# A change to a kernel

A Trainium2 kernel in raw Bass. Each change is traced through the code before it is run; then its result is given, and at the end why.

## The kernel

This version passes the check below. Parts that the changes do not touch are left out, as marked.

~~~python
from contextlib import ExitStack
import concourse.bass as bass
from concourse import mybir
F32 = mybir.dt.float32
BF16 = mybir.dt.bfloat16
I16 = mybir.dt.int16
ALU = mybir.AluOpType
ACT = mybir.ActivationFunctionType
AX = mybir.AxisListType
P = 128
B, S, H = 4, 256, 256
SC = 1601
IC = H // P
NT = B * S // P
TB = S // P
D = 128
G = 8
HPG = 2
NQ = TB * HPG
KT = (SC + P - 1) // P
TAIL = SC - (KT - 1) * P
NGB = G * B
WCOLS = 2 * HPG * D + 4 * D
CQ, CQX, CK, CV, CKX = 0, 256, 512, 640, 768
STAGE = 2 * IC * SC + 4 * IC * S
FF, NE = 128, 8
EH = NE // 2
NH1, D1 = 32, 8
HQ, R = NH1 // 4, 4 * D1
VC = 16
NBITS = 4
# ... lines 32 to 34 left out
ROUND_INT = 1.5 * 2.0 ** 23
NCH = 2 * G * HPG
WIDE = 8 * H
THREE = ((0, 0), (0, 1), (1, 0))
COLS = ["ln_w", "ln_b", "s_q", "s_qx", "s_k", "s_v"]
DCOLS = ["qln_w", "qln_b", "qxln_w", "qxln_b", "kln_w", "kln_b", "kxln_w", "kxln_b"]
SCAL = ["wq", "wqx", "wk", "wv", "pw", "pin", "gx0", "gx1", "gf0", "gf1", "scale", "bscale"]
KINDS = (("q", "wq", CQ, 256), ("qx", "wqx", CQX, 256), ("k", "wk", CK, 128), ("v", "wv", CV, 128))
SEMS = """
pe_end act_end dve_end pool_end sp_end
x_in const_in w_in0 w_in1 ctx_in0 ctx_in1 w_out0 w_out1 ctx_out0 ctx_out1 xq_out0 xq_out1 row_out
ident_zero ident_done mhalf_done rsm_made gate_tanh consts_ready
ln_stats ln_aggr ln_eps ln_rs ln_out xw_turned xw_done
w_hi w_lo_dve w_lo_pool ctx_hi ctx_lo_dve ctx_lo_pool
xq_scaled xq_clip xq_exp xq_mag xq_add xq_done
ld0 ld1 rsm_in0 rsm_in1
pa_full kn_full v_hi v_lo st_done mv_done rs_eps rs_pow nm_raw nm_done normed tk_full k_hi k_t32 k_lo
bank_full mx_part negmax exp_x exp_s tp_full p_hi p_lo tv_done sum_read pv_free clipped y_exp y_mag y_add yq_done
ty_full ty_done fill_done
wp_in0 wp_in1 wp_hi wp_lo proj_done proj_added
fw_in fw_tanh fw_coef fw_step fw_bias
ffn_in ln2_turned ln2_hi ln2_lo ln2_x32 gate_full gate_exp rank_done route_step
up_full f_tanh f_mid f_act f_gate f_turned g_hi g_lo down_full f_added
l1w_in l1w_hi l1w_lo l1_zero l1_eps6 l1_ld0 l1_ld1
xst_done xmv_done xrs_eps xrs_done xn_done xt_full xT_hi xT_lo
l1_pa l1_kn l1_sq l1_ss l1_rr0 l1_rr l1_sqrt l1_rec l1_v l1_hd l1_s0 stack_up stk_full qk_done
l1_s l1_exp l1_pv l1_os l1_ot l1_den l1_att l1_x
last_full last_mul last_add out_done
""".split()
class Mem:
    pass
def beside(j):
    return j % 3 == 1
def tb_turns():
    order = [("k", c) for c in range(10)]
    def step(it, n):
        if it < NGB and n % 2 and n // 2 >= 2:
            order.append(("k", 10 * it + n // 2 - 2))
    for n in range(4 * NGB):
        it, q = n // 4, n % 4
        last = n - 1
        for g in range(2):
            if last >= 0:
                order.append(("p", 4 * last + g))
        step(it + 1, 6 * q)
        step(it + 1, 6 * q + 1)
        step(it + 1, 6 * q + 2)
        for g in range(2, 4):
            if last >= 0:
                order.append(("p", 4 * last + g))
        step(it + 1, 6 * q + 3)
        step(it + 1, 6 * q + 4)
        if q == 1 and it:
            order.append(("y", it - 1))
        step(it + 1, 6 * q + 5)
    order += [("p", 4 * (4 * NGB - 1) + g) for g in range(4)] + [("y", NGB - 1)]
    turns = {}
    for i, user in enumerate(order):
        turns[user] = (i % 2, order[i - 2] if i >= 2 else None)
    return turns
TB_TURN = tb_turns()
def stage_begin(e, s, n):
    e.wait_ge(s["pe_end"], n)
    e.wait_ge(s["act_end"], n)
    e.wait_ge(s["dve_end"], n)
    e.wait_ge(s["pool_end"], n)
    e.wait_ge(s["sp_end"], n)
def build(nc, A, out):
    m = Mem()
    whole = ExitStack()
    with whole:
        s = {n: whole.enter_context(nc.semaphore(n)) for n in SEMS}
        m.A, m.out = A, out
        m.w_split = nc.dram_tensor("w_split", (G, P, 2 * IC * WCOLS), BF16, kind="Internal").ap()
        m.stage_d = nc.dram_tensor("stage_d", (B, P, STAGE), BF16, kind="Internal").ap()
        m.rsm_d = nc.dram_tensor("rsm_d", (P, 2 * G * HPG), F32, kind="Internal").ap()
# ... lines 111 to 117 left out
def allocate(nc, m, whole):
    def sb(ctx, name, shape, dt):
        return ctx.enter_context(nc.sbuf_tensor(name, shape, dt))
    def ps(name, shape, dt):
        return whole.enter_context(nc.psum_tensor(name, shape, dt))
    m.x = sb(whole, "x", [P, NT, H], F32)
    m.ident = sb(whole, "ident", [P, P], F32)
    m.identb = sb(whole, "identb", [P, P], BF16)
    m.mhalf = sb(whole, "mhalf", [P, 64], F32)
    m.cols = sb(whole, "cols", [P, len(COLS) * IC], F32)
# ... lines 128 to 135 left out
    m.score = ps("score", [P, 4 * 512], F32)
    m.tb = [ps("tb0", [P, 512], F32), ps("tb1", [P, 512], F32)]
    m.pv = ps("pv", [P, 512], F32)
    m.pa = ps("pa", [P, 512], F32)
    with ExitStack() as attn:
        m.catq = sb(attn, "catq", [P, NGB * 2 * NQ * P], BF16)
        with ExitStack() as c:
            m.smc = sb(c, "smc", [P, 2 * G * HPG], F32)
# ... lines 144 to 156 left out
        with ExitStack() as c:
            m.rsm = [sb(c, f"rsm{i}", [P, 2 * HPG * D], F32) for i in range(2)]
            m.stage = [sb(c, f"stage{i}", [P, STAGE], BF16) for i in range(2)]
            m.wsb = [sb(c, f"wsb{i}", [P, 2, IC, WCOLS], BF16) for i in range(2)]
            m.QT = [sb(c, f"QT{i}", [P, 2, 2, NQ * P], BF16) for i in range(2)]
            m.KS = [sb(c, f"KS{i}", [P, 2, S], BF16) for i in range(2)]
            m.VS = [sb(c, f"VS{i}", [P, 2, TB, D], BF16) for i in range(2)]
            m.KX = [sb(c, f"KX{i}", [P, 2, SC], BF16) for i in range(2)]
            m.VX = [sb(c, f"VX{i}", [P, 2, KT, D], BF16) for i in range(2)]
            m.P32 = [sb(c, f"P32_{i}", [P, SC + S], F32) for i in range(2)]
            m.PT = [sb(c, f"PT{i}", [P, 2, 512], BF16) for i in range(2)]
            m.kn = [sb(c, f"kn{i}", [P, 512], F32) for i in range(3)]
            m.t32 = [sb(c, f"t32_{i}", [P, 512], F32) for i in range(2)]
            m.ast = [sb(c, f"a_st{i}", [P, 4, 6], F32) for i in range(3)]
            m.amv = [sb(c, f"a_mv{i}", [P, 4, 2], F32) for i in range(3)]
            m.ars = [sb(c, f"a_rs{i}", [P, 4], F32) for i in range(3)]
            m.anm = [sb(c, f"a_nm{i}", [P, 4], F32) for i in range(3)]
            m.mxp = [sb(c, f"mxp{i}", [P, 2], F32) for i in range(2)]
            m.nmx = [sb(c, f"nmx{i}", [P, 2], F32) for i in range(2)]
            m.sums = [sb(c, f"sums{i}", [P, 2], F32) for i in range(2)]
            m.rsum = [sb(c, f"rsum{i}", [P, 2], F32) for i in range(2)]
            m.yq = sb(c, "yq", [P, 2, NQ, P], BF16)
            m.ye = sb(c, "ye", [P, 2, P], BF16)
            m.ym = sb(c, "ym", [P, 2, P], F32)
            m.yt = sb(c, "yt", [P, 2, P], F32)
        with ExitStack() as c:
            m.raw = [sb(c, f"raw{i}", [P, WIDE], F32) for i in range(2)]
            m.wp = sb(c, "wp", [P, 2, NCH * H], BF16)
            m.w13 = sb(c, "w13", [P, 2, 2, IC, NE * FF], BF16)
            m.w2 = sb(c, "w2", [P, 2, NE, H], BF16)
            m.b_pb = sb(c, "b_pb", [P, H, NBITS], F32)
            m.b_nb = sb(c, "b_nb", [P, H, NBITS], F32)
            m.b_bits = sb(c, "b_bits", [P, 3, NBITS], F32)
            m.b_w32 = sb(c, "b_w32", [P, IC, H], F32)
            m.b_coef = sb(c, "b_coef", [P, NBITS], F32)
            m.wg = sb(c, "wg", [P, IC, NE], F32)
            m.brow = sb(c, "brow", [P, NE], F32)
            m.f_xn = sb(c, "f_xn", [P, NT, H], F32)
            m.f_xT = sb(c, "f_xT", [P, 2, IC, NT * P], BF16)
            m.f_x32 = sb(c, "f_x32", [P, IC, NT * P], F32)
# ... lines 197 to 226 left out
def col(m, n, ic):
    at = COLS.index(n) * IC + ic
    return m.cols[:, at:at + 1]
def dcol(m, n):
    return m.dcols[:, DCOLS.index(n):DCOLS.index(n) + 1]
def sc(m, n):
    return m.scal[:, SCAL.index(n):SCAL.index(n) + 1]
def flat(t):
    return t.rearrange("p a b -> p (a b)")
def sp_prologue(e, m, s):
    A = m.A
# ... lines 238 to 242 left out
    def load_weights(g):
        p = g % 2
        if g >= 2:
            e.wait_ge(s["w_hi"], 10 * (g - 1))
            e.wait_ge(s["w_lo_dve"], 8 * (g - 1))
            e.wait_ge(s["w_lo_pool"], 2 * (g - 1))
        e.dma_start(m.wf[p][:, :, :], A["w_all"][g]).then_inc(s[f"w_in{p}"], 16)
    def load_context(c):
        p, b, ic = c % 2, c // IC, c % IC
        if c >= 2:
            e.wait_ge(s["ctx_lo_dve"], c - 1)
            e.wait_ge(s["ctx_lo_pool"], c - 1)
        e.dma_start(m.cf[p][:, :], A["ctxT"][:, ic, b, :]).then_inc(s[f"ctx_in{p}"], 16)
# ... lines 256 to 290 left out
def pool_layernorm(e, m, s, k, eps):
    e.wait_ge(s["ln_aggr"], k + 1)
    e.tensor_scalar(m.rs[:, :], m.mv[:, :, 1], eps, None, ALU.add).then_inc(s["ln_eps"], 1)
    e.wait_ge(s["ln_eps"], k + 1)
    e.tensor_tensor(m.rs[:, :], m.rs[:, :], m.mhalf[:, 0:NT], ALU.pow).then_inc(s["ln_rs"], 1)
# ... lines 296 to 329 left out
def dve_prologue(e, m, s):
    e.wait_ge(s["ident_done"], 1)
    e.tensor_copy(m.identb[:, :], m.ident[:, :])
    e.wait_ge(s["const_in"], 64)
    e.reciprocal(m.rsmc[:, :], m.smc[:, :]).then_inc(s["rsm_made"], 1)
    e.wait_ge(s["gate_tanh"], 1)
    e.tensor_scalar(m.gate[:, 0:1], m.gate[:, 0:1], sc(m, "pw"), sc(m, "pin"), ALU.mult, ALU.mult)
    for n in range(4):
        e.tensor_scalar(m.dcols[:, n:n + 1], m.dcols[:, n:n + 1], float(D) ** -0.5, None, ALU.mult)
    for n, (kind, ws, _, _) in enumerate(KINDS):
        at = COLS.index("s_" + kind) * IC
        e.tensor_scalar(m.win[:, n * IC:(n + 1) * IC], m.cols[:, at:at + IC], sc(m, ws), None, ALU.mult)
    e.reciprocal(m.rin[:, :], m.cols[:, 2 * IC:6 * IC]).then_inc(s["consts_ready"], 1)
    e.wait_ge(s["x_in"], 16)
# ... lines 344 to 346 left out
    for ic in range(IC):
        for q in range(2):
            bank = 2 * ic + q
            e.wait_ge(s["xw_turned"], bank + 1)
            e.tensor_scalar(m.xw[:, ic, q * 512:(q + 1) * 512], m.score[:, bank * 512:(bank + 1) * 512],
                            col(m, "ln_w", ic), col(m, "ln_b", ic), ALU.mult, ALU.add).then_inc(s["xw_done"], 1)
    for g in range(G):
# ... lines 354 to 364 left out
        if g % 2 == 1:
# ... lines 366 to 369 left out
            e.wait_ge(s["xq_clip"], n + 1)
            e.tensor_scalar(m.ex[:, :, :].bitcast(I16), y[:, :, :].bitcast(I16), 0x7F80, None,
                            ALU.bitwise_and).then_inc(s["xq_exp"], 1)
            e.wait_ge(s["xq_exp"], n + 1)
# ... lines 374 to 378 left out
            e.tensor_tensor(y[:, :, :], m.y32[:, :, :], m.mag[:, :, :], ALU.subtract).then_inc(s["xq_done"], 1)
    for t in m.tb:
        e.memset(t[:, :], 0.0)
    e.drain().then_inc(s["dve_end"], 1)
# ... lines 383 to 410 left out
def pe_prologue(e, m, s):
    e.wait_ge(s["ident_done"], 1)
    e.wait_ge(s["ln_out"], 2)
    for ic in range(IC):
        for q in range(2):
            bank = 2 * ic + q
            for t in range(4):
                at = bank * 512 + t * P
                i = e.transpose(m.score[:, at:at + P], m.xn[:, 4 * q + t, ic * P:(ic + 1) * P], m.ident[:, :])
            i.then_inc(s["xw_turned"], 1)
    e.drain().then_inc(s["pe_end"], 1)
def ctx_op(m, p, part, ic, a, b):
    o = (part * IC + ic) * SC
    return m.stage[p][:, o + a:o + b]
def xq_op(m, p, kind, ic, a, b):
    o = 2 * IC * SC + (kind * IC + ic) * S
    return m.stage[p][:, o + a:o + b]
def chunk_shape(j):
    if j < 2:
        return 4, D, P
    if j == 2:
        return 2, D, P
    k2 = min(2, KT - 2 * (j - 3))
    return k2, 2 * D, (P if k2 == 2 else TAIL)
def chunk_dst(m, it, j, part):
    p = it % 2
    if j < 2:
        return m.QT[p][:, j, part, :]
    if j == 2:
        return m.KS[p][:, part, :]
    blocks, _, rows = chunk_shape(j)
    at = 2 * (j - 3) * P
    return m.KX[p][:, part, at:at + (blocks - 1) * P + rows]
def chunk_norm(j):
    return "qln" if j == 0 else "qxln" if j == 1 else "kln" if j == 2 else "kxln"
def value_src_dst(m, c, part):
    it, j = c // 10, c % 10
    p, b = it % 2, c % 3
    if j == 2:
        return m.kn[b][:, 256:512].rearrange("p (s d) -> p s d", s=2), m.VS[p][:, part, :, :]
    k2, _, rows = chunk_shape(j)
    c0 = 2 * (j - 3)
    src = m.kn[b][0:rows, 0:k2 * 256].rearrange("p (s c) -> p s c", s=k2)[:, :, D:2 * D]
    return src, m.VX[p][0:rows, part, c0:c0 + k2, :]
def wait_tb(e, s, turn):
    _, before = TB_TURN[turn]
    if before is None:
        return
    kind, n = before
    if kind == "p":
        e.wait_ge(s["p_lo"], n + 1)
    elif kind == "y":
        e.wait_ge(s["ty_done"], n + 1)
    elif beside(n % 10 + 2):
        e.wait_ge(s["k_t32"], 3 * (n // 10) + (n % 10 - 2) // 3 + 1)
    else:
        e.wait_ge(s["k_hi"], n + 1)
def sp_attention(e, m, s):
    stage_begin(e, s, 1)
    def load(it):
        p, g, b = it % 2, it // B, it % B
        if it >= 2:
            e.wait_ge(s["pa_full"], 10 * (it - 1))
        e.dma_start(m.stage[p][:, :], m.stage_d[b]).then_inc(s[f"ld{p}"], 16)
        e.dma_start(m.wsb[p][:, :, :, :].rearrange("p a b c -> p (a b c)"), m.w_split[g]).then_inc(s[f"ld{p}"], 16)
    def load_rsm(it):
        p, g = it % 2, it // B
        if it >= 2:
            e.wait_ge(s["pv_free"], 4 * (it - 1))
        e.dma_start(m.rsm[p][:, :], m.rsm_d.rearrange("(g c) f -> g (c f)", g=G)[g:g + 1, :].partition_broadcast(
            P)).then_inc(s[f"rsm_in{p}"], 16)
    load(0)
    load(1)
    load_rsm(0)
    load_rsm(1)
    load(2)
    for it in range(1, NGB):
        if it + 2 < NGB:
            load(it + 2)
        if it + 1 < NGB and it >= 1:
            load_rsm(it + 1) if it + 1 >= 2 else None
    e.sem_inc(s["sp_end"], 1)
def pool_attention(e, m, s):
    stage_begin(e, s, 1)
    def step(it, n):
        if it >= NGB or n % 2 == 0:
            return
        j = n // 2
        if j < 10:
            c = 10 * it + j
            b = c % 3
            blocks, _, rows = chunk_shape(j)
            if j >= 2:
                v = 8 * it + j - 2
                src, lo = value_src_dst(m, c, 1)
                _, hi = value_src_dst(m, c, 0)
                e.wait_ge(s["v_hi"], v + 1)
                e.tensor_tensor(lo, src, hi, ALU.subtract).then_inc(s["v_lo"], 1)
            rs, nm = m.ars[b][0:rows, 0:blocks], m.anm[b][0:rows, 0:blocks]
            e.wait_ge(s["mv_done"], c + 1)
            e.tensor_scalar(rs, m.amv[b][0:rows, 0:blocks, 1], EPS5, None, ALU.add).then_inc(s["rs_eps"], 1)
            e.wait_ge(s["rs_eps"], c + 1)
            e.tensor_tensor(rs, rs, m.mhalf[0:rows, 0:blocks], ALU.pow).then_inc(s["rs_pow"], 1)
            e.wait_ge(s["rs_pow"], c + 1)
            e.tensor_tensor(nm, m.amv[b][0:rows, 0:blocks, 0], rs, ALU.mult).then_inc(s["nm_raw"], 1)
            e.wait_ge(s["nm_raw"], c + 1)
            e.tensor_scalar(nm, nm, -1.0, None, ALU.mult).then_inc(s["nm_done"], 1)
        if j >= 2:
            c = 10 * it + j - 2
            blocks, _, rows = chunk_shape(j - 2)
            width = (blocks - 1) * P + rows
            if beside(j):
                e.wait_ge(s["k_t32"], 3 * it + (j - 4) // 3 + 1)
            else:
                e.wait_ge(s["k_hi"], c + 1)
            e.tensor_tensor(chunk_dst(m, it, j - 2, 1), m.t32[c % 2][:, 0:width], chunk_dst(m, it, j - 2, 0),
                            ALU.subtract).then_inc(s["k_lo"], 1)
    def quantise(n):
        y = m.yq[:, :, n % NQ, :]
        e.wait_ge(s["y_exp"], n + 1)
        e.tensor_scalar(m.ym[:, :, :], m.ye[:, :, :], 2.0 ** -6, ROUND_F8, ALU.max, ALU.mult).then_inc(s["y_mag"], 1)
        e.wait_ge(s["y_mag"], n + 1)
        e.tensor_tensor(m.yt[:, :, :], y, m.ym[:, :, :], ALU.add).then_inc(s["y_add"], 1)
        e.wait_ge(s["y_add"], n + 1)
        e.tensor_tensor(y, m.yt[:, :, :], m.ym[:, :, :], ALU.subtract).then_inc(s["yq_done"], 1)
    for n in range(24):
        step(0, n)
    for n in range(4 * NGB):
        it, q = n // 4, n % 4
        for r in range(6):
            step(it + 1, 6 * q + r)
        if n:
            quantise(n - 1)
    quantise(4 * NGB - 1)
    e.drain().then_inc(s["pool_end"], 1)
def dve_attention(e, m, s):
    stage_begin(e, s, 1)
    def step(it, n):
        if it >= NGB or n % 2 == 0:
            return
        j, p = n // 2, it % 2
        if j < 10:
            c = 10 * it + j
            b = c % 3
            blocks, stride, rows = chunk_shape(j)
            if beside(j):
                width = 512 if j < 3 else 256 * blocks
                e.wait_ge(s["pa_full"], c + 1)
                if c >= 3:
                    e.wait_ge(s["tk_full"], c - 2)
                    e.wait_ge(s["v_lo"], values_before(c - 2))
                e.tensor_copy(m.kn[b][0:rows, 0:width], m.pa[0:rows, 0:width]).then_inc(s["kn_full"], 1)
            e.wait_ge(s["kn_full"], c + 1)
            if j >= 2:
                src, hi = value_src_dst(m, c, 0)
                if it >= 2:
                    e.wait_ge(s["tv_done"], 16 * (it - 1))
                e.tensor_copy(hi, src).then_inc(s["v_hi"], 1)
            for i in range(blocks - 1):
                e.bn_stats(m.ast[b][0:rows, i, :], m.kn[b][0:rows, i * stride:i * stride + D])
            i = blocks - 1
            e.bn_stats(m.ast[b][0:rows, i, :], m.kn[b][0:rows, i * stride:i * stride + D]).then_inc(s["st_done"], 1)
            e.wait_ge(s["st_done"], c + 1)
            for i in range(blocks - 1):
                e.bn_aggr(m.amv[b][0:rows, i, :], m.ast[b][0:rows, i, :])
            i = blocks - 1
            e.bn_aggr(m.amv[b][0:rows, i, :], m.ast[b][0:rows, i, :]).then_inc(s["mv_done"], 1)
        if j >= 2 and beside(j):
            c = 10 * it + j - 2
            blocks, _, rows = chunk_shape(j - 2)
            width = (blocks - 1) * P + rows
            w = chunk_norm(j - 2)
            e.wait_ge(s["k_hi"], c + 1)
            if c >= 2:
                e.wait_ge(s["k_lo"], c - 1)
            e.tensor_scalar(m.t32[c % 2][:, 0:width], m.tb[TB_TURN["k", c][0]][:, 0:width], dcol(m, w + "_w"),
                            dcol(m, w + "_b"), ALU.mult, ALU.add).then_inc(s["k_t32"], 1)
    def p_lo(n, g):
        bank, pt = m.tb[TB_TURN["p", 4 * n + g][0]], m.PT[g % 2]
        w = len(GROUPS[g]) * P
        e.wait_ge(s["p_hi"], 4 * n + g + 1)
        e.tensor_tensor(pt[:, 1, 0:w], bank[:, 0:w], pt[:, 0, 0:w], ALU.subtract).then_inc(s["p_lo"], 1)
    def finish(n):
        it, q, par = n // 4, n % 4, n % 2
        p, h = it % 2, q % HPG
        e.wait_ge(s["exp_s"], n + 1)
        e.reciprocal(m.rsum[par][:, :], m.sums[par][:, :]).then_inc(s["sum_read"], 1)
        e.wait_ge(s["sum_read"], n + 1)
        e.wait_ge(s["tv_done"], 4 * n + 4)
        e.wait_ge(s[f"rsm_in{p}"], 16 * (it // 2 + 1))
        if it:
            e.wait_ge(s["ty_full"], it)
        e.scalar_tensor_tensor(m.yq[:, 0, q, :], m.pv[:, 0:P], m.rsum[par][:, 0:1], m.rsm[p][:, h * D:(h + 1) * D],
                               ALU.mult, ALU.mult)
        e.scalar_tensor_tensor(m.yq[:, 1, q, :], m.pv[:, P:2 * P], m.rsum[par][:, 1:2],
                               m.rsm[p][:, (HPG + h) * D:(HPG + h + 1) * D], ALU.mult,
                               ALU.mult).then_inc(s["pv_free"], 1)
        e.wait_ge(s["pv_free"], n + 1)
        y = m.yq[:, :, q, :]
        e.tensor_scalar(y, y, FP8_MAX, -FP8_MAX, ALU.min, ALU.max).then_inc(s["clipped"], 1)
    def quantise(n):
        e.wait_ge(s["clipped"], n + 1)
        if n:
            e.wait_ge(s["yq_done"], n)
        e.tensor_scalar(m.ye[:, :, :].bitcast(I16), m.yq[:, :, n % NQ, :].bitcast(I16), 0x7F80, None,
                        ALU.bitwise_and).then_inc(s["y_exp"], 1)
    def turn_y(it):
        e.wait_ge(s["ty_full"], it + 1)
        e.tensor_copy(m.catq[:, it * 2 * NQ * P:(it + 1) * 2 * NQ * P],
                      m.tb[TB_TURN["y", it][0]][:, :].bitcast(BF16)).then_inc(s["ty_done"], 1)
    for n in range(24):
        step(0, n)
    for n in range(4 * NGB):
        it, q, par = n // 4, n % 4, n % 2
        if n:
            p_lo(n - 1, 0)
            p_lo(n - 1, 1)
        step(it + 1, 6 * q)
        e.wait_ge(s["bank_full"], 4 * n + 2)
        e.tensor_reduce(m.mxp[par][:, 0:1], m.score[:, 0:SPLITX], AX.X, ALU.max)
        step(it + 1, 6 * q + 1)
        step(it + 1, 6 * q + 2)
        e.wait_ge(s["bank_full"], 4 * n + 4)
        if n >= 2:
            e.wait_ge(s["exp_s"], n - 1)
        e.tensor_reduce(m.nmx[par][:, 1:2], m.score[:, SELF0:SELF0 + S], AX.X, ALU.max, negate=True)
        e.tensor_reduce(m.mxp[par][:, 1:2], m.score[:, SPLITX:SC], AX.X, ALU.max).then_inc(s["mx_part"], 1)
        e.wait_ge(s["mx_part"], n + 1)
        e.tensor_reduce(m.nmx[par][:, 0:1], m.mxp[par][:, :], AX.X, ALU.max, negate=True).then_inc(s["negmax"], 1)
        if n:
            p_lo(n - 1, 2)
            p_lo(n - 1, 3)
        step(it + 1, 6 * q + 3)
        step(it + 1, 6 * q + 4)
        if q == 1 and it:
            turn_y(it - 1)
        if n:
            finish(n - 1)
        step(it + 1, 6 * q + 5)
        if n:
            quantise(n - 1)
    n = 4 * NGB - 1
    for g in range(4):
        p_lo(n, g)
    finish(n)
    quantise(n)
    turn_y(NGB - 1)
    e.drain().then_inc(s["dve_end"], 1)
def values_before(c):
    return 8 * (c // 10) + max(0, c % 10 - 2)
def act_attention(e, m, s):
    stage_begin(e, s, 1)
    def step(it, n):
        if it >= NGB:
            return
        j, p = n // 2, it % 2
        if n % 2 == 0:
            if j >= 2:
                c = 10 * it + j - 2
                b = c % 3
                blocks, stride, rows = chunk_shape(j - 2)
                e.wait_ge(s["nm_done"], c + 1)
                for i in range(blocks):
                    row = m.kn[b][0:rows, i * stride:i * stride + D]
                    a = e.activation(row, row, ACT.Identity, bias=m.anm[b][0:rows, i:i + 1],
                                     scale=m.ars[b][0:rows, i:i + 1])
                a.then_inc(s["normed"], 1)
            return
        if j < 10 and not beside(j):
            c = 10 * it + j
            b = c % 3
            blocks, _, rows = chunk_shape(j)
            width = 512 if j < 3 else 256 * blocks
            e.wait_ge(s["pa_full"], c + 1)
            if c >= 3:
                e.wait_ge(s["tk_full"], c - 2)
                e.wait_ge(s["v_lo"], values_before(c - 2))
            e.copy(m.kn[b][0:rows, 0:width], m.pa[0:rows, 0:width]).then_inc(s["kn_full"], 1)
        if j >= 2:
            c = 10 * it + j - 2
            blocks, _, rows = chunk_shape(j - 2)
            width = (blocks - 1) * P + rows
            w = chunk_norm(j - 2)
            bank = m.tb[TB_TURN["k", c][0]][:, 0:width]
            e.wait_ge(s["tk_full"], c + 1)
            if not beside(j):
                if c >= 2:
                    e.wait_ge(s["k_lo"], c - 1)
                e.activation(m.t32[c % 2][:, 0:width], bank, ACT.Identity, scale=dcol(m, w + "_w"),
                             bias=dcol(m, w + "_b"))
            if it >= 2:
                e.wait_ge(s["bank_full"], 16 * (it - 1))
            e.activation(chunk_dst(m, it, j - 2, 0), bank, ACT.Identity, scale=dcol(m, w + "_w"),
                         bias=dcol(m, w + "_b")).then_inc(s["k_hi"], 1)
    def p_hi(n, g):
        w = len(GROUPS[g]) * P
        e.wait_ge(s["tp_full"], 4 * n + g + 1)
        if 4 * n + g >= 2:
            e.wait_ge(s["tv_done"], 4 * n + g - 1)
        e.copy(m.PT[g % 2][:, 0, 0:w], m.tb[TB_TURN["p", 4 * n + g][0]][:, 0:w]).then_inc(s["p_hi"], 1)
    for n in range(24):
        step(0, n)
    for n in range(4 * NGB):
        it, q, par = n // 4, n % 4, n % 2
        if n:
            p_hi(n - 1, 0)
# ... lines 717 to 724 left out
        if n >= 2:
            e.wait_ge(s["tp_full"], 4 * (n - 1))
            e.wait_ge(s["sum_read"], n - 1)
        e.activation(m.P32[par][:, 0:SC], m.score[:, 0:SC], ACT.Exp, bias=m.nmx[par][:, 0:1],
                     accum_out=m.sums[par][:, 1:2]).then_inc(s["exp_x"], 1)
        e.activation(m.P32[par][:, SC:SC + S], m.score[:, SELF0:SELF0 + S], ACT.Exp, bias=m.nmx[par][:, 1:2],
                     accum_out=m.sums[par][:, 0:1]).then_inc(s["exp_s"], 1)
        step(it + 1, 6 * q + 3)
        step(it + 1, 6 * q + 4)
        step(it + 1, 6 * q + 5)
    for g in range(4):
        p_hi(4 * NGB - 1, g)
    e.drain().then_inc(s["act_end"], 1)
SELF0 = 3 * 512 + P
BANKS = [[(1, 0, 512, 0)], [(1, 512, 1024, 512)], [(1, 1024, 1536, 1024)], [(1, 1536, SC, 1536), (0, 0, S, SELF0)]]
SPLITX = 1024
CHUNKS = [(1, t, t * P, P if t < KT - 1 else TAIL) for t in range(KT)] + [(0, t, SC + t * P, P) for t in range(TB)]
GROUPS = [CHUNKS[0:4], CHUNKS[4:8], CHUNKS[8:12], CHUNKS[12:15]]
BANK_NEEDS = (5, 7, 9, 10)
def pe_attention(e, m, s):
    stage_begin(e, s, 1)
    def product(dst, it, kind, tt, c0, width):
        p = it % 2
        for n, (ic, part) in enumerate((i, j) for i in range(IC) for j in range(2)):
            i = e.matmul(dst, xq_op(m, p, kind, ic, tt * P, (tt + 1) * P), m.wsb[p][:, part, ic, c0:c0 + width],
                         start=(n == 0), stop=(n == 3))
        return i
    def step(it, n):
        if it >= NGB or n % 2 == 0:
            return
        j, p = n // 2, it % 2
        if j < 10:
            c = 10 * it + j
            if j == 0:
                e.wait_ge(s[f"ld{p}"], 32 * (it // 2 + 1))
            if c:
                e.wait_ge(s["kn_full"], c)
            if j < 2:
                for tt in range(TB):
                    i = product(m.pa[:, tt * 256:(tt + 1) * 256], it, j, tt, (CQ, CQX)[j], 256)
            elif j == 2:
                for tt in range(TB):
                    product(m.pa[:, tt * P:(tt + 1) * P], it, 2, tt, CK, D)
                    i = product(m.pa[:, 256 + tt * P:256 + (tt + 1) * P], it, 3, tt, CV, D)
            else:
                k2, _, rows = chunk_shape(j)
                for h in range(k2):
                    t = 2 * (j - 3) + h
                    for k, (ic, a, w) in enumerate((ic, a, w) for ic in range(IC) for a, w in THREE):
                        i = e.matmul(m.pa[0:rows, h * 256:(h + 1) * 256], ctx_op(m, p, a, ic, t * P, t * P + rows),
                                     m.wsb[p][:, w, ic, CKX:CKX + 256], start=(k == 0), stop=(k == 5))
            i.then_inc(s["pa_full"], 1)
        if j >= 2:
            c = 10 * it + j - 2
            blocks, stride, rows = chunk_shape(j - 2)
            bank, b = m.tb[TB_TURN["k", c][0]], c % 3
            e.wait_ge(s["normed"], c + 1)
            wait_tb(e, s, ("k", c))
            for i in range(blocks):
                t = e.transpose(bank[:, i * P:i * P + rows], m.kn[b][0:rows, i * stride:i * stride + D],
                                m.ident[0:rows, 0:rows])
            t.then_inc(s["tk_full"], 1)
    def scores(n, bank):
        it, q = n // 4, n % 4
        p = it % 2
        if q == 0:
            e.wait_ge(s["k_lo"], 10 * it + BANK_NEEDS[bank])
        if n:
            e.wait_ge(s["exp_s" if bank == 3 else "exp_x"], n)
        for kind, a, b, at in BANKS[bank]:
            keys = m.KX[p] if kind else m.KS[p]
            for k, (qp, kp) in enumerate(((0, 0), (0, 1), (1, 0))):
                i = e.matmul(m.score[:, at:at + b - a], m.QT[p][:, kind, qp, q * P:(q + 1) * P], keys[:, kp, a:b],
                             start=(k == 0), stop=(k == 2))
        i.then_inc(s["bank_full"], 1)
    def turn_p(n, g):
        bank = m.tb[TB_TURN["p", 4 * n + g][0]]
        if g == 0:
            e.wait_ge(s["exp_s"], n + 1)
        wait_tb(e, s, ("p", 4 * n + g))
        for k, (_, _, at, keys) in enumerate(GROUPS[g]):
            i = e.transpose(bank[0:keys, k * P:(k + 1) * P], m.P32[n % 2][:, at:at + keys], m.ident[:, :])
        i.then_inc(s["tp_full"], 1)
    def times_v(n, g):
        it = n // 4
        p = it % 2
        if g == 0:
            if n % 4 == 0:
                e.wait_ge(s["v_lo"], 8 * (it + 1))
            if n:
                e.wait_ge(s["pv_free"], n)
        e.wait_ge(s["p_lo"], 4 * n + g + 1)
        for k, (kind, t, _, keys) in enumerate(GROUPS[g]):
            V = m.VX[p] if kind else m.VS[p]
            at = P if kind else 0
            end = KT - 1 if kind else TB - 1
            for r, (a, v) in enumerate(((0, 0), (0, 1), (1, 0))):
                i = e.matmul(m.pv[:, at:at + D], m.PT[g % 2][0:keys, a, k * P:(k + 1) * P], V[0:keys, v, t, :],
                             start=(t == 0 and r == 0), stop=(t == end and r == 2))
        i.then_inc(s["tv_done"], 1)
    def turn_y(it):
        bank = m.tb[TB_TURN["y", it][0]][:, :].bitcast(BF16)
        e.wait_ge(s["yq_done"], 4 * (it + 1))
        wait_tb(e, s, ("y", it))
        for k in range(2 * NQ):
            i = e.transpose(bank[:, k * P:(k + 1) * P], m.yq[:, k // NQ, k % NQ, :], m.identb[:, :])
        i.then_inc(s["ty_full"], 1)
    for n in range(24):
        step(0, n)
    for n in range(4 * NGB):
        it, q = n // 4, n % 4
        if n:
            turn_p(n - 1, 0)
        scores(n, 0)
        if n:
            turn_p(n - 1, 1)
        scores(n, 1)
        step(it + 1, 6 * q)
        step(it + 1, 6 * q + 1)
        if n:
            times_v(n - 1, 0)
        scores(n, 2)
        scores(n, 3)
        step(it + 1, 6 * q + 2)
        if n:
            turn_p(n - 1, 2)
            times_v(n - 1, 1)
            turn_p(n - 1, 3)
        step(it + 1, 6 * q + 3)
        step(it + 1, 6 * q + 4)
        if q == 1 and it:
            turn_y(it - 1)
        if n:
            times_v(n - 1, 2)
            times_v(n - 1, 3)
        step(it + 1, 6 * q + 5)
    for g in range(4):
        turn_p(4 * NGB - 1, g)
        times_v(4 * NGB - 1, g)
    turn_y(NGB - 1)
    e.drain().then_inc(s["pe_end"], 1)
def accumulators(m):
    return [m.score[:, t * 512:t * 512 + H] for t in range(4)] + [b[:, 0:H] for b in (*m.tb, m.pv, m.pa)]
def raw_parts(m):
    A = m.A
    out = [(flat(A["wprojT"][:, c * 8:(c + 1) * 8, :]), m.wp[:, 0, c * WIDE:(c + 1) * WIDE],
            m.wp[:, 1, c * WIDE:(c + 1) * WIDE]) for c in range(NCH // 8)]
    out += [(flat(A[n]), flat(m.w13[:, i, 0, :, :]), flat(m.w13[:, i, 1, :, :])) for i, n in enumerate(("w1T", "w3T"))]
    return out + [(flat(A["w2T"]), flat(m.w2[:, 0, :, :]), flat(m.w2[:, 1, :, :]))]
def sp_middle(e, m, s):
    A = m.A
    stage_begin(e, s, 2)
    for k, (src, _, _) in enumerate(raw_parts(m)):
        if k >= 2:
            e.wait_ge(s["wp_lo"], k - 1)
        e.dma_start(m.raw[k % 2][:, :], src).then_inc(s[f"wp_in{k % 2}"], 16)
    e.wait_ge(s["wp_lo"], 7)
    e.dma_start(m.raw[0][:, :], A["pweight"].rearrange("p a b c -> p (a b c)")).then_inc(s["wp_in0"], 16)
# ... lines 883 to 889 left out
def pool_middle(e, m, s):
    stage_begin(e, s, 2)
    for k in range(NE):
        i = e.memset(m.route["rank"][:, :, k:k + 1], float(NE - k))
    i.then_inc(s["rank_done"], 1)
    pool_layernorm(e, m, s, 2, EPS5)
    e.drain().then_inc(s["pool_end"], 1)
def dve_ffn_weights(e, m, s):
    step = [0]
    def then(i):
        step[0] += 1
        i.then_inc(s["fw_step"], 1)
        e.wait_ge(s["fw_step"], step[0])
    bits, coef = m.b_bits, m.b_coef
    e.wait_ge(s["fw_coef"], 1)
    then(e.tensor_scalar(coef[:, :], coef[:, :], 1.0, None, ALU.add))
    then(e.reciprocal(coef[:, :], coef[:, :]))
    then(e.tensor_tensor(coef[:, :], coef[:, :], bits[:, 0, :], ALU.mult))
# ... lines 908 to 925 left out
def dve_router(e, m, s):
    t, mx = m.route, m.r_mx
    step = [0]
    def then(i):
        step[0] += 1
        i.then_inc(s["route_step"], 1)
        e.wait_ge(s["route_step"], step[0])
    def wide(ap):
        return ap.unsqueeze(2).broadcast_to([P, NT, NE])
    e.wait_ge(s["ffn_in"], 32)
    e.wait_ge(s["gate_exp"], 1)
    then(e.tensor_scalar(t["ex"][:, :, :], t["ex"][:, :, :], 1.0, None, ALU.add))
    then(e.reciprocal(t["sig"][:, :, :], t["ex"][:, :, :]))
    then(e.tensor_tensor(t["s1"][:, :, :], t["sig"][:, :, :], m.brow[:, :].unsqueeze(1).broadcast_to([P, NT, NE]),
# ... lines 940 to 954 left out
def dve_middle(e, m, s):
# ... lines 956 to 989 left out
    def turn(n):
        i = n % 2
        e.wait_ge(s["g_hi"], n + 1)
        e.tensor_tensor(m.f_gT[i][:, 1, :], m.tb[i][:, :], m.f_gT[i][:, 0, :], ALU.subtract).then_inc(s["g_lo"], 1)
    def down(n):
        if n % 2 == 0:
            return
        t = n // 2
        e.wait_ge(s["down_full"], n + 1)
        e.scalar_tensor_tensor(m.x[:, t, :], (m.pv, m.pa)[t % 2][:, 0:H], m.gate[:, 2:3], m.x[:, t, :], ALU.mult,
                               ALU.add).then_inc(s["f_added"], 1)
    for n in range(2 * NT + 2):
# ... lines 1002 to 1008 left out
def act_middle(e, m, s):
# ... lines 1010 to 1021 left out
    for k in range(4):
        ic, q = k // 2, k % 2
        at = slice(q * 512, (q + 1) * 512)
        bank = m.score[:, k * 512:(k + 1) * 512]
        e.wait_ge(s["ln2_turned"], k + 1)
        e.copy(m.f_xT[:, 0, ic, at], bank).then_inc(s["ln2_hi"], 1)
        e.wait_ge(s["ln2_lo"], k + 1)
        e.copy(m.f_x32[:, ic, at], bank).then_inc(s["ln2_x32"], 1)
    e.wait_ge(s["gate_full"], 1)
    e.activation(m.route["ex"][:, :, :].rearrange("p a b -> p (a b)"), m.pv[:, 0:NT * NE], ACT.Exp,
                 scale=-1.0).then_inc(s["gate_exp"], 1)
    def up(n):
        i = n % 2
        e.wait_ge(s["up_full"], 2 * n + 1)
        if n >= 2:
            e.wait_ge(s["f_gate"], n - 1)
        e.activation(m.f_th[i][:, :], m.score[:, 2 * i * 512:(2 * i + 1) * 512], ACT.Tanh,
                     scale=0.5).then_inc(s["f_tanh"], 1)
    def turn(n):
        i = n % 2
        e.wait_ge(s["f_turned"], n + 1)
        if n >= 2:
            e.wait_ge(s["down_full"], n - 1)
        e.copy(m.f_gT[i][:, 0, :], m.tb[i][:, :]).then_inc(s["g_hi"], 1)
    for n in range(2 * NT + 1):
        if n < 2 * NT:
# ... lines 1048 to 1051 left out
def pe_middle(e, m, s):
    stage_begin(e, s, 2)
    acc = accumulators(m)
    for quarter in range(NCH // 8):
        e.wait_ge(s["wp_lo"], quarter + 1)
        for t in range(NT):
            b, tt = t // TB, t % TB
            for chunk in range(8 * quarter, 8 * (quarter + 1)):
                g, x_, h = chunk // (2 * HPG), chunk // HPG % 2, chunk % HPG
                at = ((g * B + b) * 2 * NQ + (x_ * TB + tt) * HPG + h) * P
                for part in range(2):
                    last = (chunk, part) == (NCH - 1, 1)
                    i = e.matmul(acc[t], m.catq[:, at:at + P], m.wp[:, part, chunk * H:(chunk + 1) * H],
                                 start=(chunk == 0 and part == 0), stop=last)
            if quarter == NCH // 8 - 1:
                i.then_inc(s["proj_done"], 1)
# ... lines 1068 to 1077 left out
    for t in range(NT):
        for ic in range(IC):
            i = e.matmul(m.pv[:, t * NE:(t + 1) * NE], m.f_x32[:, ic, t * P:(t + 1) * P], m.wg[:, ic, :],
                         start=(ic == 0), stop=(ic == IC - 1))
    i.then_inc(s["gate_full"], 1)
    def up(n):
        t, hf, i = n // 2, n % 2, n % 2
        if n == 0:
            e.wait_ge(s["wp_lo"], 7)
        if n >= 2:
            e.wait_ge(s["f_act"], n - 1)
        for w in range(2):
            bank = m.score[:, (2 * i + w) * 512:(2 * i + w + 1) * 512]
            for k, (ic, a, b) in enumerate((ic, a, b) for ic in range(IC) for a, b in THREE):
                r = e.matmul(bank, m.f_xT[:, a, ic, t * P:(t + 1) * P], m.w13[:, w, b, ic, hf * 512:(hf + 1) * 512],
                             start=(k == 0), stop=(k == 5))
            r.then_inc(s["up_full"], 1)
    def turn(n):
        i = n % 2
        e.wait_ge(s["f_gate"], n + 1)
        if n >= 2:
            e.wait_ge(s["g_lo"], n - 1)
        for j in range(EH):
            r = e.transpose(m.tb[i][:, j * P:(j + 1) * P], m.f_g[i][:, j * FF:(j + 1) * FF], m.ident[:, :])
        r.then_inc(s["f_turned"], 1)
    def down(n):
        t, hf, i = n // 2, n % 2, n % 2
        acc = (m.pv, m.pa)[t % 2]
        e.wait_ge(s["g_lo"], n + 1)
        if n == 0:
            e.wait_ge(s["gate_exp"], 1)
        if t >= 2 and hf == 0:
            e.wait_ge(s["f_added"], t - 1)
        for j in range(EH):
# ... lines 1112 to 1125 left out
def l1_slots(n):
    out = []
    if n == 0:
        out.append(("norm_start", 0))
    if n == 1:
        out.append(("norm_end", 0))
    for c in range(L1C):
        if c < TB and n == 2 + 3 * c:
            out.append(("turn_x", c))
        if n == 3 + 3 * c:
            out.append(("product", c))
        if n == 7 + 3 * c:
            out.append(("stack", c))
    for c in range(L1C):
        if n == 9 + 3 * c:
            out.append(("finish", c))
    return out
L1_SLOTS = 3 + 3 * (L1C - 1) + 7
def l1_rows(c):
    return TAIL if c == L1C - 1 else P
def sp_layer1(e, m, s):
    A = m.A
    stage_begin(e, s, 3)
    wf = l1_raw(m)
    e.dma_start(wf, A["l1_wT"]).then_inc(s["l1w_in"], 16)
    for b in range(B):
        if b >= 2:
            e.wait_ge(s["l1_pa"], L1C * (b - 1))
        e.dma_start(m.stg[b % 2][:, :, :, :].rearrange("p a b c -> p (a b c)"),
                    m.stage_d[b, :, 0:2 * IC * SC]).then_inc(s[f"l1_ld{b % 2}"], 16)
    e.sem_inc(s["sp_end"], 1)
def l1_raw(m):
    return m.V1[1][:, :, :, :].rearrange("p a b c -> p (a b c)")[:, 0:IC * 3 * H].rearrange("p (i c) -> p i c", i=IC)
def pool_layer1(e, m, s):
# ... lines 1160 to 1167 left out
    def prepare(b, n):
        for what, c in l1_slots(n):
            if what == "norm_start":
                e.wait_ge(s["xmv_done"], b + 1)
                e.tensor_scalar(m.l1_rs[:, :], m.l1_mv[:, :, 1], EPS5, None, ALU.add).then_inc(s["xrs_eps"], 1)
                e.wait_ge(s["xrs_eps"], b + 1)
                e.tensor_tensor(m.l1_rs[:, :], m.l1_rs[:, :], m.mhalf[:, 0:TB], ALU.pow).then_inc(s["xrs_done"], 1)
            elif what == "product" and b:
                k, rows = L1C * b + c, l1_rows(c)
                ss, rr = m.l1_ss[k % 3][0:rows, :], m.l1_rr[k % 3][0:rows, :]
# ... lines 1178 to 1185 left out
def dve_layer1(e, m, s):
# ... lines 1187 to 1190 left out
    e.memset(m.eps6[:, :], EPS6).then_inc(s["l1_eps6"], 1)
    e.memset(m.pv[:, :], 0.0).then_inc(s["l1_eps6"], 1)
    def prepare(b, n):
        p = b % 2
        for what, c in l1_slots(n):
# ... lines 1196 to 1198 left out
            if what == "norm_start":
# ... lines 1200 to 1205 left out
                i.then_inc(s["xmv_done"], 1)
            elif what == "norm_end":
                e.wait_ge(s["xrs_done"], b + 1)
                e.wait_ge(s["xmv_done"], b + 1)
# ... lines 1210 to 1214 left out
                i.then_inc(s["xn_done"], 1)
            elif what == "turn_x":
                e.wait_ge(s["xT_hi"], TB * b + c + 1)
                e.tensor_tensor(m.l1_xT[:, 1, :, :].rearrange("p i t -> p (i t)"), m.tb[0][:, 0:IC * P],
                                m.l1_xT[:, 0, :, :].rearrange("p i t -> p (i t)"),
                                ALU.subtract).then_inc(s["xT_lo"], 1)
            elif what == "product":
                e.wait_ge(s["l1_kn"], k + 1)
                e.tensor_tensor(m.l1_sq[0:rows, :], kn[0:rows, :], kn[0:rows, :], ALU.mult).then_inc(s["l1_sq"], 1)
# ... lines 1224 to 1226 left out
                if b == 0:
                    rr = m.l1_rr[k % 3][0:rows, :]
                    e.wait_ge(s["l1_sqrt"], c + 1)
                    e.reciprocal(rr, rr).then_inc(s["l1_rec"], 1)
            elif what == "stack":
                st = m.l1_stack[k % 2]
                twice = heads.unsqueeze(2).broadcast_to([rows, NH1, 2, D1])
# ... lines 1234 to 1249 left out
            elif what == "finish":
# ... lines 1251 to 1261 left out
                else:
                    at = (c - TB) * P
                    e.tensor_copy(m.KT1[p][:, :, at:at + rows], bank).then_inc(s["qk_done"], 1)
    def copied(b, hq):
        h = HQ * b + hq
        e.wait_ge(s["l1_pv"], L1S * b + KT * (hq + 1))
        if h >= 2:
            e.wait_ge(s["l1_ot"], h - 1)
        e.tensor_copy(m.OS[h % 2][:, :], m.pv[:, 0:S]).then_inc(s["l1_os"], 1)
    def third(b, hq):
        h = HQ * b + hq
        v = m.tb[0][:, 0:TB * P].rearrange("p (t h c) -> p t h c", t=TB, h=4)
        xs = m.x[:, TB * b:TB * (b + 1), hq * R:(hq + 1) * R]
        e.wait_ge(s["l1_ot"], h + 1)
        e.reciprocal(m.den[:, :, :], v[:, :, :, D1]).then_inc(s["l1_den"], 1)
        e.wait_ge(s["l1_den"], h + 1)
        e.tensor_tensor(m.att[:, :, :, :], v[:, :, :, 0:D1],
                        m.den[:, :, :].unsqueeze(3).broadcast_to([P, TB, 4, D1]), ALU.mult).then_inc(s["l1_att"], 1)
        e.wait_ge(s["l1_att"], h + 1)
        e.scalar_tensor_tensor(xs, m.att[:, :, :, :].rearrange("p t h d -> p t (h d)"), m.gate[:, 1:2], xs, ALU.mult,
                               ALU.add).then_inc(s["l1_x"], 1)
# ... lines 1283 to 1294 left out
def act_layer1(e, m, s):
# ... lines 1296 to 1298 left out
    def prepare(b, n):
        p = b % 2
        for what, c in l1_slots(n):
            k, rows = L1C * b + c, l1_rows(c)
            if what == "turn_x":
                e.wait_ge(s["xt_full"], TB * b + c + 1)
                if b or c:
                    q = TB * b + c
                    e.wait_ge(s["l1_pa"], L1C * ((q - 1) // TB) + (q - 1) % TB + 1)
                e.copy(m.l1_xT[:, 0, :, :].rearrange("p i t -> p (i t)"), m.tb[0][:, 0:IC * P]).then_inc(s["xT_hi"], 1)
            elif what == "product":
                e.wait_ge(s["l1_pa"], k + 1)
# ... lines 1311 to 1325 left out
    def first(b, i):
        k = L1S * b + i
        rows = TAIL if i % KT == KT - 1 else P
        e.wait_ge(s["l1_s"], k + 1)
        if k >= 3:
            e.wait_ge(s["l1_pv"], k - 2)
        e.activation(m.P1[k % 3][0:rows, :], m.score[0:rows, (k % 2) * 1024:(k % 2 + 1) * 1024], ACT.Exp,
                     scale=float(D1) ** -0.5).then_inc(s["l1_exp"], 1)
# ... lines 1334 to 1402 left out
    def second(b, i):
        p, hq, t, k = b % 2, i // KT, i % KT, L1S * b + i
        rows = P if t < KT - 1 else TAIL
        e.wait_ge(s["l1_exp"], k + 1)
        if t == 0:
            h = HQ * b + hq
            e.wait_ge(s["l1_os"], h) if h else e.wait_ge(s["l1_eps6"], 2)
        for j in range(4):
            r = e.matmul(m.pv[j * R:j * R + VC, 0:S], m.V1[p][0:rows, t, 4 * hq + j, :],
                         m.P1[k % 3][0:rows, j * S:(j + 1) * S], start=(t == 0), stop=(t == KT - 1),
                         skip_group_check=True)
        r.then_inc(s["l1_pv"], 1)
    def third(b, hq):
        h = HQ * b + hq
        e.wait_ge(s["l1_os"], h + 1)
        if hq == 0:
            e.wait_ge(s["xT_lo"], TB * min(B, b + 2))
        if h:
            e.wait_ge(s["l1_att"], h)
        for tt in range(TB):
            r = e.transpose(m.tb[0][:, tt * P:(tt + 1) * P], m.OS[h % 2][:, tt * P:(tt + 1) * P], m.ident[:, :])
        r.then_inc(s["l1_ot"], 1)
# ... lines 1425 to 1439 left out
def sp_last(e, m, s):
    stage_begin(e, s, 4)
    for t in range(NT):
        e.wait_ge(s["last_add"], t + 1)
        e.dma_start(m.out[t * P:(t + 1) * P, :], m.x[:, t, :]).then_inc(s["out_done"], 16)
    e.wait_ge(s["out_done"], 16 * NT)
def pool_last(e, m, s):
    stage_begin(e, s, 4)
    pool_layernorm(e, m, s, 3, EPS5)
# ... lines 1449 to 1463 left out
def act_last(e, m, s):
    stage_begin(e, s, 4)
    for k in range(4):
        ic, q = k // 2, k % 2
        e.wait_ge(s["ln2_turned"], 4 + k + 1)
        e.copy(m.g_xT[:, 0, ic, q * 512:(q + 1) * 512], m.score[:, k * 512:(k + 1) * 512]).then_inc(s["ln2_hi"], 1)
# ... lines 1470 to 1486 left out
def sp_program(e, m, s):
    sp_prologue(e, m, s)
    sp_attention(e, m, s)
    sp_middle(e, m, s)
    sp_layer1(e, m, s)
    sp_last(e, m, s)
def pool_program(e, m, s):
    pool_prologue(e, m, s)
    pool_attention(e, m, s)
    pool_middle(e, m, s)
    pool_layer1(e, m, s)
    pool_last(e, m, s)
def dve_program(e, m, s):
    dve_prologue(e, m, s)
    dve_attention(e, m, s)
    dve_middle(e, m, s)
    dve_layer1(e, m, s)
    dve_last(e, m, s)
def act_program(e, m, s):
    act_prologue(e, m, s)
    act_attention(e, m, s)
    act_middle(e, m, s)
    act_layer1(e, m, s)
    act_last(e, m, s)
def pe_program(e, m, s):
    pe_prologue(e, m, s)
    pe_attention(e, m, s)
    pe_middle(e, m, s)
    pe_layer1(e, m, s)
    pe_last(e, m, s)
def kernel(**inputs):
# ... lines 1518 to 1522 left out
    for name, a in layout(np, inputs).items():
        arrays["in_" + name] = a
        A[name] = nc.dram_tensor("in_" + name, a.shape, mybir.dt.from_np(a.dtype), kind="ExternalInput").ap()
    out = nc.dram_tensor("out_0", (B * S, H), F32, kind="ExternalOutput").ap()
# ... lines 1527 to 1532 left out
    def chunked(w):
        return w.reshape(w.shape[0] // P, P, -1).transpose(1, 0, 2)
# ... lines 1535 to 1570 left out
~~~

## The check

Each version is built for the chip and then run in the instruction-level simulator with its race detector on. The run must end, and the outputs must be finite and agree with the reference within bounds. A version can fail by a data race, a semaphore race, a deadlock, NaN or inf, wrong values, a read of memory that it has not written, or a refusal by the build. The simulator fills memory that was never written with NaN and refuses most reads of bytes that still belong to an earlier tile.

## Change 1, to the kernel above

~~~diff
--- before.py
+++ after.py
@@ -50,7 +50,7 @@
 ld0 ld1 rsm_in0 rsm_in1
 pa_full kn_full v_hi v_lo st_done mv_done rs_eps rs_pow nm_raw nm_done normed tk_full k_hi k_t32 k_lo
 bank_full mx_part negmax exp_x exp_s tp_full p_hi p_lo tv_done sum_read pv_free clipped y_exp y_mag y_add yq_done
-ty_full ty_done fill_done
+ty_done fill_done
 wp_in0 wp_in1 wp_hi wp_lo proj_done proj_added
 fw_in fw_tanh fw_coef fw_step fw_bias
 ffn_in ln2_turned ln2_hi ln2_lo ln2_x32 gate_full gate_exp rank_done route_step
@@ -84,10 +84,8 @@
                 order.append(("p", 4 * last + g))
         step(it + 1, 6 * q + 3)
         step(it + 1, 6 * q + 4)
-        if q == 1 and it:
-            order.append(("y", it - 1))
         step(it + 1, 6 * q + 5)
-    order += [("p", 4 * (4 * NGB - 1) + g) for g in range(4)] + [("y", NGB - 1)]
+    order += [("p", 4 * (4 * NGB - 1) + g) for g in range(4)]
     turns = {}
     for i, user in enumerate(order):
         turns[user] = (i % 2, order[i - 2] if i >= 2 else None)
@@ -175,7 +173,7 @@
             m.nmx = [sb(c, f"nmx{i}", [P, 2], F32) for i in range(2)]
             m.sums = [sb(c, f"sums{i}", [P, 2], F32) for i in range(2)]
             m.rsum = [sb(c, f"rsum{i}", [P, 2], F32) for i in range(2)]
-            m.yq = sb(c, "yq", [P, 2, NQ, P], BF16)
+            m.yq = [sb(c, f"yq{i}", [P, 2, NQ, P], BF16) for i in range(2)]
             m.ye = sb(c, "ye", [P, 2, P], BF16)
             m.ym = sb(c, "ym", [P, 2, P], F32)
             m.yt = sb(c, "yt", [P, 2, P], F32)
@@ -459,8 +457,6 @@
     kind, n = before
     if kind == "p":
         e.wait_ge(s["p_lo"], n + 1)
-    elif kind == "y":
-        e.wait_ge(s["ty_done"], n + 1)
     elif beside(n % 10 + 2):
         e.wait_ge(s["k_t32"], 3 * (n // 10) + (n % 10 - 2) // 3 + 1)
     else:
@@ -479,6 +475,11 @@
             e.wait_ge(s["pv_free"], 4 * (it - 1))
         e.dma_start(m.rsm[p][:, :], m.rsm_d.rearrange("(g c) f -> g (c f)", g=G)[g:g + 1, :].partition_broadcast(
             P)).then_inc(s[f"rsm_in{p}"], 16)
+    def turn_y(it):
+        e.wait_ge(s["yq_done"], 4 * (it + 1))
+        e.dma_start_transpose(
+            m.catq[:, it * 2 * NQ * P:(it + 1) * 2 * NQ * P].rearrange("p (k q) -> p k q", q=P),
+            m.yq[it % 2][:, :, :, :].rearrange("p a b d -> p (a b d)")).then_inc(s["ty_done"], 16)
     load(0)
     load(1)
     load_rsm(0)
@@ -489,6 +490,9 @@
             load(it + 2)
         if it + 1 < NGB and it >= 1:
             load_rsm(it + 1) if it + 1 >= 2 else None
+        turn_y(it - 1)
+    turn_y(NGB - 1)
+    e.wait_ge(s["ty_done"], 16 * NGB)
     e.sem_inc(s["sp_end"], 1)
 def pool_attention(e, m, s):
     stage_begin(e, s, 1)
@@ -526,7 +530,7 @@
             e.tensor_tensor(chunk_dst(m, it, j - 2, 1), m.t32[c % 2][:, 0:width], chunk_dst(m, it, j - 2, 0),
                             ALU.subtract).then_inc(s["k_lo"], 1)
     def quantise(n):
-        y = m.yq[:, :, n % NQ, :]
+        y = m.yq[n // 4 % 2][:, :, n % NQ, :]
         e.wait_ge(s["y_exp"], n + 1)
         e.tensor_scalar(m.ym[:, :, :], m.ye[:, :, :], 2.0 ** -6, ROUND_F8, ALU.max, ALU.mult).then_inc(s["y_mag"], 1)
         e.wait_ge(s["y_mag"], n + 1)
@@ -598,26 +602,22 @@
         e.wait_ge(s["sum_read"], n + 1)
         e.wait_ge(s["tv_done"], 4 * n + 4)
         e.wait_ge(s[f"rsm_in{p}"], 16 * (it // 2 + 1))
-        if it:
-            e.wait_ge(s["ty_full"], it)
-        e.scalar_tensor_tensor(m.yq[:, 0, q, :], m.pv[:, 0:P], m.rsum[par][:, 0:1], m.rsm[p][:, h * D:(h + 1) * D],
+        if it >= 2:
+            e.wait_ge(s["ty_done"], 16 * (it - 1))
+        e.scalar_tensor_tensor(m.yq[p][:, 0, q, :], m.pv[:, 0:P], m.rsum[par][:, 0:1], m.rsm[p][:, h * D:(h + 1) * D],
                                ALU.mult, ALU.mult)
-        e.scalar_tensor_tensor(m.yq[:, 1, q, :], m.pv[:, P:2 * P], m.rsum[par][:, 1:2],
+        e.scalar_tensor_tensor(m.yq[p][:, 1, q, :], m.pv[:, P:2 * P], m.rsum[par][:, 1:2],
                                m.rsm[p][:, (HPG + h) * D:(HPG + h + 1) * D], ALU.mult,
                                ALU.mult).then_inc(s["pv_free"], 1)
         e.wait_ge(s["pv_free"], n + 1)
-        y = m.yq[:, :, q, :]
+        y = m.yq[p][:, :, q, :]
         e.tensor_scalar(y, y, FP8_MAX, -FP8_MAX, ALU.min, ALU.max).then_inc(s["clipped"], 1)
     def quantise(n):
         e.wait_ge(s["clipped"], n + 1)
         if n:
             e.wait_ge(s["yq_done"], n)
-        e.tensor_scalar(m.ye[:, :, :].bitcast(I16), m.yq[:, :, n % NQ, :].bitcast(I16), 0x7F80, None,
+        e.tensor_scalar(m.ye[:, :, :].bitcast(I16), m.yq[n // 4 % 2][:, :, n % NQ, :].bitcast(I16), 0x7F80, None,
                         ALU.bitwise_and).then_inc(s["y_exp"], 1)
-    def turn_y(it):
-        e.wait_ge(s["ty_full"], it + 1)
-        e.tensor_copy(m.catq[:, it * 2 * NQ * P:(it + 1) * 2 * NQ * P],
-                      m.tb[TB_TURN["y", it][0]][:, :].bitcast(BF16)).then_inc(s["ty_done"], 1)
     for n in range(24):
         step(0, n)
     for n in range(4 * NGB):
@@ -642,8 +642,6 @@
             p_lo(n - 1, 3)
         step(it + 1, 6 * q + 3)
         step(it + 1, 6 * q + 4)
-        if q == 1 and it:
-            turn_y(it - 1)
         if n:
             finish(n - 1)
         step(it + 1, 6 * q + 5)
@@ -654,7 +652,6 @@
         p_lo(n, g)
     finish(n)
     quantise(n)
-    turn_y(NGB - 1)
     e.drain().then_inc(s["dve_end"], 1)
 def values_before(c):
     return 8 * (c // 10) + max(0, c % 10 - 2)
@@ -822,13 +819,6 @@
                 i = e.matmul(m.pv[:, at:at + D], m.PT[g % 2][0:keys, a, k * P:(k + 1) * P], V[0:keys, v, t, :],
                              start=(t == 0 and r == 0), stop=(t == end and r == 2))
         i.then_inc(s["tv_done"], 1)
-    def turn_y(it):
-        bank = m.tb[TB_TURN["y", it][0]][:, :].bitcast(BF16)
-        e.wait_ge(s["yq_done"], 4 * (it + 1))
-        wait_tb(e, s, ("y", it))
-        for k in range(2 * NQ):
-            i = e.transpose(bank[:, k * P:(k + 1) * P], m.yq[:, k // NQ, k % NQ, :], m.identb[:, :])
-        i.then_inc(s["ty_full"], 1)
     for n in range(24):
         step(0, n)
     for n in range(4 * NGB):
@@ -852,8 +842,6 @@
             turn_p(n - 1, 3)
         step(it + 1, 6 * q + 3)
         step(it + 1, 6 * q + 4)
-        if q == 1 and it:
-            turn_y(it - 1)
         if n:
             times_v(n - 1, 2)
             times_v(n - 1, 3)
@@ -861,7 +849,6 @@
     for g in range(4):
         turn_p(4 * NGB - 1, g)
         times_v(4 * NGB - 1, g)
-    turn_y(NGB - 1)
     e.drain().then_inc(s["pe_end"], 1)
 def accumulators(m):
     return [m.score[:, t * 512:t * 512 + H] for t in range(4)] + [b[:, 0:H] for b in (*m.tb, m.pv, m.pa)]
~~~

### Trace

1. The diff, in order.
 - SEMS: `ty_full` goes; `ty_done` stays.
 - `tb_turns`: the `("y", …)` entries go, so the tb0/tb1 alternation shifts.
 - `allocate`: `m.yq` becomes two tiles, each [P, 2, 4, 128] BF16.
 - `wait_tb`: the "y" branch goes.
 - `sp_attention`: new `turn_y(it)`, a DMA transpose from `m.yq[it % 2]` to a slice of `m.catq`, adding 16 to `ty_done`; it is called once per iteration and once after the loop, then a wait for `16 * NGB`.
 - `pool_attention` and `dve_attention`: `yq` is indexed by parity; `finish` waits on `ty_done` instead of `ty_full`; the DVE `turn_y` goes.
 - `pe_attention`: the transposes through `identb` and both calls go.

2. Names and space. Does any printed use of `ty_full` or a "y" turn survive? The diff removes the wait in `finish`, both `turn_y` bodies and all their calls, so none does in the printed lines. The extra tile costs 2*4*128*2 = 2048 bytes per partition. The printed attention tiles come to about 127,000 bytes before the change and the printed whole-kernel ones with `catq` (65,536) to about 74,800. The new sum is near 203,900 of about 208 KiB. Lines 128 to 135 of `allocate` are left out, so the total is not closed, but the visible ones leave about 9 KB.

3. PSUM turns. Does removing "y" leave a bank reused early? `turns[user] = (i % 2, order[i - 2] …)` is computed from the shortened list, so writer and readers look up the same new bank. `wait_tb` waits for `p_lo` after a "p" user, and for `k_t32` or `k_hi` after a "k" user, which are the last readers of those banks. The PE order of the remaining users is unchanged by deleting one kind. Closed by the lookup being shared.

4. Operand legality. The Trainium skill's DMA page asks for HWDGE, a 2-byte dtype, an SBUF destination, a partition count that is a multiple of 16 and 32-byte alignment. The issuer is SP, the dtype BF16, the destination `catq`, the partitions 128, and the slice offset is 1024 elements = 2048 bytes per `it`. The source is [128, 1024], the destination [128, 8, 128]. Block k should hold the transpose of source columns 128k to 128k+127, the value the removed PE transposes gave at `k // NQ, k % NQ`. All transposes come from one queue, so the two-stream corruption does not apply. The builder's handling of the 3-D destination is not shown.

5. Data into the transpose. `e.wait_ge(s["yq_done"], 4 * (it + 1))` precedes each issue. For it = 0 it needs 4, reached when Pool's `quantise(3)` has subtracted into `yq[0]`; for it = 31 it needs 128. Pool's quantisation waits its own chain per n, and DVE waits `yq_done` n before the next `y_exp`, so the four writes are finished. Closed.

6. SP progress. Can the new wait starve a load? The SP loop for it = 1 does load(3) (wait `pa_full` 20), load_rsm(2) (wait `pv_free` 4), then turn_y(0) (wait `yq_done` 4). Next comes load(4), waiting `pa_full` 30. Context products of item 2 run during item 1's turns and need load(2), already issued. `finish` for item 2 needs rsm 2 and transpose 0, both ahead in the queue. At the end `ty_done` 512 = 16*32 matches 32 transposes. No cycle.

7. The stage boundary. `catq` is read in `pe_middle` after `stage_begin`, which waits for `sp_end`, and SP adds that after `ty_done` 512. At that value all 32 DMAs are complete, because no other increment exists. That wait closes.

8. Reuse of `yq`. `finish(n)` now has `if it >= 2: e.wait_ge(s["ty_done"], 16 * (it - 1))`. For it = 2 (n = 8) it wants 16, meant as transpose 0 complete, before writing `yq[0]`. For it = 3 it wants 32, meant as transposes 0 and 1; for it = 31 it wants 480. The counts are right if the increments arrive DMA by DMA. Can transpose it-1 be in flight at that point?

9. Run it = 2. DVE reaches `finish(8)` in loop turn n = 9. In turn n = 8 it issued `finish(7)` and `quantise(7)`; Pool's `quantise(7)` raises `yq_done` to 8, the condition for transpose 1. DVE's own `quantise(8)` with its `yq_done` 8 wait comes after `finish(8)`, but nothing stops Pool reaching 8 before it. SP then issues transpose 1. Between turn_y(0) and turn_y(1) SP waits only `pa_full` 30, `pv_free` 8 and `yq_done` 8. Does any of these depend on transpose 0 finishing? `finish` for items 0 and 1 has no `ty_done` wait because `it >= 2` is false, and the other two come from PE and DVE work that does not touch `catq`. So transposes 0 and 1 can both be outstanding while DVE waits for 16.

10. Middle trip, it = 16. `finish(64)` wants 240, that is transposes 0 to 14. Transpose 15 needs `yq_done` 64, whose chain passes `finish(63)`, which wanted 224, transposes 0 to 13. So 14 and 15 may again overlap, and increments of 15 can help reach 240 while 14 is unfinished.

11. Does queue order rescue it? The Trainium skill's DMA page says completion is not FIFO per issuing engine, that a DMA's 16 come from engines finishing independently (for HWDGE part may be posted at once), and that two DMAs in flight on one semaphore let a wait pass before the earlier one has landed. It asks for one semaphore per in-flight slot. Here `ty_done` is one for both parities, unlike `ld0/ld1` and `rsm_in0/rsm_in1`. No printed line waits for `ty_done` between two transposes on SP. The wait can therefore be met by a different DMA's increments, and it is followed by a write to `yq[0]` that transpose 0 may still be reading.

12. Weighing. The new buffers, bank turns, SP order and last total hold on the printed lines. The fault is the shared semaphore: from it = 2 the wait in `finish` can be met by increments of two unordered DMAs. The lack of ordering is structural, so a detector that judges by ordering meets it whatever the timing. The overwrite of `yq` is its consequence and ranks after it. The remaining doubt is whether the simulator's detector treats DMAs of one queue as ordered. The forecast is a semaphore race on `ty_done`.

Verdict before the run: it fails with a semaphore race (chance of passing: 19 in 100).

### Result

The version failed with a semaphore race.

~~~text
SemaphoreRace: DVE (I-6145) waits for semaphore $178 ty_done >= 16, which can be met by SP (I-209) (incremented it to 16) and also by SP (I-216) (incremented it to 32): on hardware the wait may pass after either.
~~~

## Trying a fix

Step 11 found it. DVE's `ty_done >= 16` is the wait in `finish` at it = 2; SP's I-209 and I-216, bringing 16 and 32, fit the transposes `turn_y(0)` and `turn_y(1)`, both unordered. Each `yq` parity needs its own semaphore, including in SP's last wait.

~~~diff
--- before.py
+++ after.py
@@ -51,5 +51,5 @@
 pa_full kn_full v_hi v_lo st_done mv_done rs_eps rs_pow nm_raw nm_done normed tk_full k_hi k_t32 k_lo
 bank_full mx_part negmax exp_x exp_s tp_full p_hi p_lo tv_done sum_read pv_free clipped y_exp y_mag y_add yq_done
-ty_done fill_done
+ty_done0 ty_done1 fill_done
 wp_in0 wp_in1 wp_hi wp_lo proj_done proj_added
 fw_in fw_tanh fw_coef fw_step fw_bias
@@ -480,5 +480,5 @@
         e.dma_start_transpose(
             m.catq[:, it * 2 * NQ * P:(it + 1) * 2 * NQ * P].rearrange("p (k q) -> p k q", q=P),
-            m.yq[it % 2][:, :, :, :].rearrange("p a b d -> p (a b d)")).then_inc(s["ty_done"], 16)
+            m.yq[it % 2][:, :, :, :].rearrange("p a b d -> p (a b d)")).then_inc(s[f"ty_done{it % 2}"], 16)
     load(0)
     load(1)
@@ -493,5 +493,6 @@
         turn_y(it - 1)
     turn_y(NGB - 1)
-    e.wait_ge(s["ty_done"], 16 * NGB)
+    e.wait_ge(s["ty_done0"], 16 * (NGB // 2))
+    e.wait_ge(s["ty_done1"], 16 * (NGB // 2))
     e.sem_inc(s["sp_end"], 1)
 def pool_attention(e, m, s):
@@ -604,5 +605,5 @@
         e.wait_ge(s[f"rsm_in{p}"], 16 * (it // 2 + 1))
         if it >= 2:
-            e.wait_ge(s["ty_done"], 16 * (it - 1))
+            e.wait_ge(s[f"ty_done{p}"], 16 * (it // 2))
         e.scalar_tensor_tensor(m.yq[p][:, 0, q, :], m.pv[:, 0:P], m.rsum[par][:, 0:1], m.rsm[p][:, h * D:(h + 1) * D],
                                ALU.mult, ALU.mult)
~~~

At it = 2 the wait counts only transpose 0; transpose 2 needs `yq_done` 12, whose chain passes that wait. At it = 31 it wants 240, the fifteen odd transposes 1 to 29. The last waits want 256 each, 32 transposes in all. The semaphore count returns to that of the passing kernel. The open risks are the values that the 3-D transpose writes, which the first message may have hidden, and left-out uses of `ty_done`. A pass is likely. Chance of passing: 85 in 100.

The patched version passed the check.

The pass confirms the per-parity `ty_done0`/`ty_done1` counts and, within the check's bounds, the values of the 3-D transpose; the patched version was not run on a chip. The patch cures the fault: transposes of opposite parity may still overlap, and both `yq` tiles and the DMA transpose stay, so nothing of the change is given up. The printed lines show no other place to mend. The hunks were tested only together.

## Why change 1 failed

The rule is on the Trainium skill's DMA page: a DMA's completion counts come from engines that finish independently, so two DMAs in flight on one semaphore can meet a wait together. Before the change `finish` waited for `ty_full`, which PE alone raised, once per item after its transposes.

By that page a chip may overwrite `yq[0]` while transpose 0 still reads it, which would corrupt `catq`; not run there.

The trace in hindsight. Steps 9 to 11 decided it, and they hold. The counts of steps 8 and 10 recompute: 16, 32, 480, 240, 224. The space sum of step 2 also recomputes: 127,040 + 74,800 + 2,048 = 203,888 bytes.

Step 2 stayed open on left-out lines of `allocate`, and step 4 on the builder's handling of the 3-D destination. The patched version keeps both the second `yq` and that transpose and passes, so the build accepts them. Step 12's doubt is settled by the message for this wait: the detector does not treat the increments of these two DMAs on SP's queue as ordered.

To carry over. When a wait counts the completion of one DMA and a later DMA increments the same semaphore, check that the later increments are ordered after that wait, or after the increments that the wait counts. If they are ordered after neither, a cumulative count does not say which buffer is free.
